# A change to a kernel

A Trainium2 kernel in raw Bass for eight cores. Each change is traced through the code before it is run; then its result is given, and at the end why.

## The inputs

The reference program's inputs, by name, type and shape, before any split over the cores:

~~~text
x: float32 [128, 64, 256]
adj: float32 [64, 64]
L0_gnn_Wg0: float32 [256, 256]
L0_gnn_bg0: float32 [256]
L0_gnn_Wg1: float32 [256, 256]
L0_gnn_bg1: float32 [256]
L0_gnn_Wih: float32 [4, 1024, 256]
L0_gnn_Whh: float32 [4, 1024, 256]
L0_gnn_bih: float32 [4, 1024]
L0_gnn_bhh: float32 [4, 1024]
L1_gnn_W1: float32 [256, 512]
L1_gnn_W2: float32 [512, 1024]
L1_gnn_W3: float32 [1024, 256]
L2_gnn_W1: float32 [256, 128]
L2_gnn_b1: float32 [128]
L2_gnn_W2: float32 [128, 256]
L2_gnn_b2: float32 [256]
L3_gnn_W_lin: float32 [256, 256]
L3_gnn_W_val: float32 [256, 256]
L3_gnn_a: float32 [4, 64]
L3_gnn_W_out: float32 [256, 256]
L3_gnn_src: int32 [512]
L3_gnn_dst: int32 [512]
~~~

## The kernel

This version passes the check below. Parts that the changes do not touch are left out, as marked.

~~~python
from contextlib import ExitStack
import concourse.bass as bass
from concourse import mybir
ALU = mybir.AluOpType
ACT = mybir.ActivationFunctionType
F32 = mybir.dt.float32
BF16 = mybir.dt.bfloat16
F32R = mybir.dt.float32r
I32 = mybir.dt.int32
AX_X = mybir.AxisListType.X
CORES = 8
BATCH, T, D = 128 // CORES, 64, 256
P = 128
GB = BATCH
GT = GB * T
TILES = GT // P
HALF = TILES // 2
HN = HALF * P
EDGES = 512
HEADS = 4
CH = EDGES // P
ROWS = GB * HEADS
BANK = 512
# ... lines 24 to 26 left out
SECTIONS = 24
MID = T // 2
NARROWINGS = 3
# ... lines 30 to 41 stand in the diff
def col(ap):
    return ap.rearrange("p (n o) -> p n o", o=1)
def lstm_units():
# ... lines 45 to 51 left out
UNIT_AT = {u: n for n, u in enumerate(UNITS)}
FORGETS = [sum(1 for x in UNITS[:n] if x[2] > 0) for n in range(NU + 1)]
AX, H1, Y0, H2, RANK = 0, 2, 4, 6, 8
# ... lines 55 to 64 stand in the diff
S2U = ZZ + 1
W2U = S2U + 8
B2U = W2U + 1
# ... lines 68 to 71 left out
XWQU = XW1U + 2
HID = XWQU + 2
SEEDS = (H1, H1 + 1, H2, H2 + 1, X2, X2 + 1, HID)
SLOTS = 3
# ... lines 76 to 99 left out
class Semaphores:
    def __init__(self, ctx, nc):
        def sem(name):
            return ctx.enter_context(nc.semaphore(name))
# ... lines 104 to 107 left out
        self.lstm_in, self.w1_in = sem("lstm_weights_in"), sem("layer1_weights_in")
        self.centre_made, self.parts_sb, self.wa_sb = sem("centring_made"), sem("weighted_queries_sb"), sem("head_sums_sb")
        self.edges_in, self.w23_in = sem("edges_in"), sem("layers23_weights_in")
        self.made, self.blocks_made, self.bias_made = sem("iotas_made"), sem("blocks_made"), sem("lstm_bias_made")
# ... lines 112 to 116 left out
        self.filled, self.emptied = sem("psum_filled"), sem("psum_emptied")
# ... lines 118 to 120 left out
        self.pool_own = sem("pool_own")
        self.mean_sb, self.sq_sb, self.scale_sb = sem("mean_sb"), sem("squares_sb"), sem("scale_sb")
        self.norm_sb = [sem("first_half_normed"), sem("second_half_normed")]
# ... lines 124 to 134 left out
        N = T
# ... lines 136 to 146 left out
        self.YT = sb("b_yt", [P, 2, GT])
# ... lines 148 to 150 left out
        self.ecol = sb("b_ecol", [P, 2, CH])
# ... lines 152 to 173 left out
        N = T
        self.pidx_i, self.iota_i = sb("pidx_i", [P, P], I32), sb("iota_i", [P, P], I32)
        self.pidx, self.iota = sb("pidx", [P, P]), sb("iota", [P, P])
        self.ones = sb("ones", [N, P])
# ... lines 178 to 187 left out
def layers_0_1(nc, dram, keep):
    N = T
    with ExitStack() as ctx:
        def sb(name, shape, dt=F32):
            return ctx.enter_context(nc.sbuf_tensor(name, shape, dt))
        S = Semaphores(ctx, nc)
        ps = keep["ps"]
        ident, E, X, lstm_w = keep["ident"], keep["edges"], keep["X"], keep["lstm_w"]
        hh = Householder(sb)
        adj, adjT = sb("adj_sb", [N, N]), sb("adjT_sb", [P, N])
        bda, bdw = sb("bd_adjT", [P, P]), sb("bd_wT", [P, P])
# ... lines 199 to 219 left out
        WXT = lstm_w[:, 12288:14336].rearrange("p (c n) -> p c n", c=2)
# ... lines 221 to 225 left out
        sums, sumsq, nmean = (sb(n, [P, TILES]) for n in ("row_sums", "row_squares", "neg_mean"))
        var, rstd, shift = (sb(n, [P, TILES]) for n in ("row_var", "row_rstd", "row_shift"))
        tri = Tridiagonal(sb)
        E6, E7 = ps[:, 6, :], ps[:, 7, :]
        def banks(unit):
            b = 2 * (unit % SLOTS)
            return ps[:, b:b + 2, :]
# ... lines 233 to 237 left out
        def _(sp):
# ... lines 239 to 243 left out
            for h in range(2):
                quarter = slice(HALF * h, HALF * h + HALF // 2)
                sp.dma_start(X[:, quarter, :], x_rows[:, quarter, :]).then_inc(S.x_in[h], 16)
# ... lines 247 to 257 left out
            for tile, name in ((W1, "L1_W1"), (W2, "L1_W2"), (W3, "L1_W3")):
                sp.dma_start(tile[:, :, :], dram[name].rearrange(by_rows, p=P)).then_inc(S.w1_in, 16)
# ... lines 260 to 282 left out
        def _(pool):
            g = nc.gpsimd
            g.iota(hh.pidx_i[:, :], pattern=[[0, P]], base=0, channel_multiplier=1).then_inc(S.made, 1)
            g.iota(hh.iota_i[:, :], pattern=[[1, P]], base=0, channel_multiplier=0).then_inc(S.made, 1)
            g.memset(hh.mhalf_pow[:, :], -0.5).then_inc(S.made, 1)
            g.memset(hh.ones[:, :], 1.0).then_inc(S.made, 1)
# ... lines 289 to 291 left out
            g.iota(E.node_i[:, :], pattern=[[0, 1]], base=0, channel_multiplier=1).then_inc(S.made, 1)
            g.iota(E.col_i[:, :], pattern=[[0, 2], [1, N]], base=0, channel_multiplier=0).then_inc(S.made, 1)
            g.iota(E.pos_i[:, :], pattern=[[1, EDGES]], base=0, channel_multiplier=0).then_inc(S.made, 1)
            g.iota(E.key_i[:, :], pattern=[[P, CH]], base=0, channel_multiplier=1).then_inc(S.made, 1)
# ... lines 296 to 311 left out
            node, src_f, dst_f, ecol = E.node, E.src_f, E.dst_f, E.ecol
# ... lines 313 to 329 left out
            pool.wait_ge(S.emptied, RANK + 1)
# ... lines 331 to 353 left out
            g.tensor_scalar(CENTRE[:, 0, :], ident[:, :], -1.0 / D, None, ALU.add).then_inc(S.centre_made, 1)
            g.memset(CENTRE[:, 1, :], -1.0 / D).then_inc(S.centre_made, 1)
            def layer_norm(half_at, n):
                first, second = slice(0, HALF), slice(HALF, TILES)
                def mean(t, unit):
                    pool.wait_ge(S.emptied, unit + 1)
                    g.tensor_scalar(nmean[:, t], sums[:, t], -1.0 / D, None, ALU.mult).then_inc(S.mean_sb, 1)
                def root(t, k):
                    pool.wait_ge(S.sq_sb, k)
                    chain(g.tensor_scalar(var[:, t], sumsq[:, t], 1.0 / D, LN_EPS, ALU.mult, ALU.add))
                    chain(g.tensor_tensor(rstd[:, t], var[:, t], E.mhalf[:, :], ALU.pow))
# ... lines 365 to 367 left out
                    mean(second, half_at + 1)
                else:
                    mean(second, half_at + 1)
# ... lines 371 to 378 stand in the diff
                    pool.wait_ge(S.filled, XTU + 2)
                    for q in range(HALF, TILES):
                        g.tensor_scalar(X[:, q, :], X[:, q, :], nmean[:, q:q + 1], rstd[:, q:q + 1], ALU.add, ALU.mult)
            layer_norm(TOK, 0)
            pool.wait_ge(S.emptied, COLS + 1)
# ... lines 384 to 387 left out
            pool.wait_ge(S.emptied, AA + 1)
            g.tensor_tensor(E.ES[0:N, :], E.ES[0:N, :], E.SRC[0:N, :], ALU.mult).then_inc(S.z_in, 1)
            pool.wait_ge(S.emptied, WCU + 1)
# ... lines 391 to 402 left out
            pool.wait_ge(S.emptied, XW1U + 2)
            chain(g.tensor_tensor(E.XWa[:, :, :], E.XWa[:, :, :], col(rstd[:, :]).to_broadcast([P, TILES, HEADS]), ALU.mult))
        @block.tensor
        def _(pe):
            def eigen_matmuls():
# ... lines 408 to 423 left out
                nc.tensor.transpose(E7[0:N, 128:128 + P], hh.M[:, :], ident[:, :]).then_inc(S.tr_out, 1)
                yield SETUP_COLS
                for it in range(1 + NARROWINGS):
# ... lines 427 to 429 left out
                    if it == 0:
                        yield POINT_COLS
                        pe.wait_ge(S.points_in, 1)
                        mm(E7[:, 448:449], tri.left_of[:, :], tri.one[:, :], start=True, stop=True).then_inc(S.points_out, 1)
                    yield PASS_COLS[it] if it < NARROWINGS else LAST_COLS
                pe.wait_ge(S.tr_in, 2)
                mm(E7[0:N, 320:384], hh.ones[:, 0:N], hh.DG[:, :], start=True, stop=True).then_inc(S.tr_out, 1)
                yield FACTOR_COLS
                pe.wait_ge(S.tr_in, 3)
                mm(E7[:, 384:448], keep["bd_UT"][:, :], tri.QP[:, :], start=True, stop=True).then_inc(S.tr_out, 1)
                yield SWAP_COLS
                pe.wait_ge(S.tr_in, 4)
                mm(E7[0:N, 448:512], ident[:, N:P], tri.ZP[:, :], start=True, stop=True).then_inc(S.tr_out, 1)
                yield SIGN_COLS
                pe.wait_ge(S.tr_in, 5)
                mm(E7[0:N, 128:128 + P], tri.Zs[:, :], tri.pair_sum[0:N, :], start=True, stop=True).then_inc(S.tr_out, 1)
                yield OUT_COLS
                pe.wait_ge(S.tr_in, 6)
# ... lines 448 to 454 stand in the diff
                    n *= size
# ... lines 456 to 462 stand in the diff
                    return nc.tensor.matmul(out[:, part:n], lhsT, high, **flags)
                ins = nc.tensor.matmul(out, lhsT, rhs, **flags)
                left[0] -= n
# ... lines 466 to 471 stand in the diff
            def slot(unit):
                if unit >= SLOTS:
                    pe.wait_ge(S.emptied, unit - SLOTS + 1)
                return banks(unit)
            def open_for_seed(unit, opened=S.opened):
                any_16 = hh.ones[:, :].bitcast(BF16)
                for c in range(2):
# ... lines 479 to 484 stand in the diff
                        last = mm(out[:, c, t * P:(t + 1) * P], src[:, tok + t, chunk * P:(chunk + 1) * P], mat[:, :],
                                  start=first, stop=(first or t == HALF - 1))
                return last
# ... lines 488 to 490 left out
            nc.tensor.matmul(E6[:, 0:N], hh.ones[:, :], adjT[0:N, :], start=True, stop=True)\
                .then_inc(S.rowsum_ps, 1)
            pe.wait_ge(S.blocks_made, 1)
# ... lines 494 to 500 stand in the diff
            mix_nodes(slot(AX + 1), X, range(2), bda, True, HALF).then_inc(S.filled, 1)
            open_for_seed(H1 + 1)
            pe.wait_ge(S.w0_in, 32)
            for h in range(2):
                out = slot(H1 + h)
                pe.wait_ge(S.emptied, AX + h + 1)
                pe.wait_ge(S.seeded, h + 1)
                for oc in range(2):
                    for kc in range(2):
                        last = mm(out[:, oc, :], Wg0[:, kc, oc * P:(oc + 1) * P], AXT[:, kc, h * HN:(h + 1) * HN],
                                  start=False, stop=(kc == 1))
                last.then_inc(S.filled, 1)
            for h in range(2):
                out = slot(Y0 + h)
                pe.wait_ge(S.emptied, H1 + h + 1)
# ... lines 516 to 522 left out
            for h in range(2):
                out = slot(H2 + h)
                pe.wait_ge(S.emptied, Y0 + h + 1)
                pe.wait_ge(S.seeded, 2 + h + 1)
                last = mix_nodes(out, Y, range(2), bda, False, 4 * h)
                last.then_inc(S.filled, 1)
            out = slot(RANK)
            pe.wait_ge(S.smaller_sb, CH)
            for c in range(CH):
                for k in range(CH):
# ... lines 533 to 542 stand in the diff
                src = HT if p == 1 else HB
                gates = (0, 1, 3) if step == 0 else (0, 1, 2, 3)
                wide = {0: 0, 1: 2, 2: 1, 3: 3}
                def part(fc, weights, rhs, first, final):
# ... lines 547 to 553 left out
                if (p, step) == (MAX_SKIP, 0):
                    slot(LSTM + u + 1)
                    for half, done in enumerate((UNIT_AT[(3, 0, 2, 1)] + 1, windows_done(p, tile))):
                        pe.wait_ge(S.h_sb, done)
                        cols = slice(half * P, half * P + P)
# ... lines 559 to 569 left out
                if (p, tile) == (1, 2):
                    pe.wait_ge(S.emptied, H2 + 2)
                if step == 0 and windows_done(p, tile):
                    pe.wait_ge(S.h_sb, windows_done(p, tile))
                for fc in range(2):
                    slot(LSTM + u + fc)
                    last = part(fc, Wih[:, p - 1], lambda kc: windows(src, kc, p, tile, step), True, step == 0)
                    if step == 0:
                        last.then_inc(S.filled, 1)
                if step > 0:
                    pe.wait_ge(S.h_sb, UNIT_AT[(p, tile, step - 1, 1)] + 1)
# ... lines 581 to 587 stand in the diff
                    mm(out[:, j, :], ident[:, :], X[:, 4 * h + 2 * j:4 * h + 2 * j + 2, :], start=True, stop=False)
            pe.wait_ge(S.h_sb, NU)
            pe.wait_ge(S.kept_sb, 2)
            for h in range(2):
                out = banks(TOK + h)
                for j in range(2):
                    for t in range(2):
                        for fc in range(2):
                            tok = (4 * h + 2 * j + t) * P
                            last = mm(out[:, j, t * D + fc * P:t * D + (fc + 1) * P], HF[:, fc, tok:tok + P],
                                      ident[:, :], start=False, stop=(t == 1 and fc == 1))
                last.then_inc(S.filled, 1)
            out = slot(SORT)
            pe.wait_ge(S.place_sb, CH)
            for q in range(2):
                for c in range(CH):
# ... lines 604 to 623 stand in the diff
            for c in range(2):
                for at, w in ((0, slice(Q_AT, V_AT)), (D, slice(0, HIDDEN))):
                    for kc in range(2):
                        mm(out[:, c, at:at + w.stop - w.start], CENTRE[:, (kc + c) % 2, :], E.W[:, kc, w],
# ... lines 628 to 637 stand in the diff
                            last = mm(out[:, t, :], WXT[:, kc, tok:tok + P], W1[:, kc, :], start=(kc == 0),
                                      stop=(kc == 1))
                    last.then_inc(S.filled, 1)
            pe.wait_ge(S.dst_made, 1)
            mm(slot(AA)[0:N, 0, :], E.adjT[:, :], E.DST[0:N, :], start=True, stop=True).then_inc(S.filled, 1)
            for h in range(2):
                for j in range(2):
                    out = slot(WSU + 2 * h + j)
                    pe.wait_ge(S.emptied, S1U + 2 * h + 2)
                    mix_nodes(out, S1, range(2 * j, 2 * j + 2), bdw, True, 4 * h).then_inc(S.filled, 1)
            pe.wait_ge(S.z_in, 1)
            mm(slot(ZZ)[:, 0, :], hh.ones[:, :], E.ES[0:N, :], start=True, stop=True).then_inc(S.filled, 1)
            for h in range(2):
                for j in range(4):
                    out = slot(S2U + 4 * h + j)
                    pe.wait_ge(S.emptied, WSU + 2 * h + 2)
# ... lines 654 to 659 left out
            for unit, left_side in ((W2U, lambda kc: W2T[:, kc, :]),
                                    (B2U, lambda kc: E.b2_col[:, kc:kc + 1].to_broadcast([P, P]))):
                out = slot(unit)
                if unit == W2U:
                    pe.wait_ge(S.emptied, WCU + 1)
# ... lines 665 to 669 left out
            for h in range(2):
                out = slot(Y3 + h)
                pe.wait_ge(S.emptied, S2U + 4 * h + 4)
# ... lines 673 to 678 left out
            for h in range(2):
                out = slot(X2 + h)
                pe.wait_ge(S.emptied, Y3 + h + 1)
                pe.wait_ge(S.seeded, 4 + h + 1)
                for j in range(2):
                    t = 4 * h + 2 * j
                    last = mm(out[:, j, :], bdw[:, :], Y1[:, t:t + 2, :], start=False, stop=True)
                last.then_inc(S.filled, 1)
            for h in range(2):
                out = slot(XTU + h)
# ... lines 689 to 696 stand in the diff
                    last = mm(out, XT[:, kc, (4 * h + t) * P:(4 * h + t + 1) * P], w[:, kc, :], start=(kc == 0),
                              stop=(kc == 1))
                return last
            for h in range(2):
                out = slot(XW1U + h)
                pe.wait_ge(S.emptied, XTU + h + 1)
                for t in range(HALF):
# ... lines 704 to 706 left out
            for h in range(2):
                out = slot(XWQU + h)
                for t in range(HALF):
# ... lines 710 to 725 left out
        def _(act):
# ... lines 727 to 729 left out
            for h in range(2):
                quarter = slice(HALF * h + HALF // 2, HALF * h + HALF)
                act.dma_start(X[:, quarter, :], x_rows[:, quarter, :]).then_inc(S.x_in[h], 16)
# ... lines 733 to 735 left out
            def empty(unit, out, func):
                act.wait_ge(S.filled, unit + 1)
                a(out, banks(unit), func).then_inc(S.emptied, 1)
            def by_tiles(unit):
                return banks(unit).rearrange("p b (t n) -> p (b t) n", n=D)
            def norm_sums(unit, half):
# ... lines 742 to 745 left out
                last.then_inc(S.emptied, 1)
            def norm_squares(half):
                act.wait_ge(S.mean_sb, half + 1)
# ... lines 749 to 752 left out
            def norm_scale(half):
                act.wait_ge(S.scale_sb, half // 2 + 1)
                t0 = (half % 2) * HALF
                for t in range(t0, t0 + HALF):
                    last = a(X[:, t, :], X[:, t, :], ACT.Identity, bias=shift[:, t:t + 1], scale=rstd[:, t:t + 1])
                last.then_inc(S.norm_sb[1], 1)
# ... lines 759 to 770 left out
            a(rowsum[:, :], E6[:, 0:N], ACT.Copy).then_inc(S.rowsum_sb, 1)
# ... lines 772 to 784 left out
            for h in range(2):
                act.wait_ge(S.filled, H2 + h + 1)
                for nodes in (slice(0, T),) if h == 0 else (slice(0, MID), slice(MID, T)):
# ... lines 788 to 790 left out
                    last.then_inc(S.emptied if nodes.stop == T else S.first_nodes_sb, 1)
            act.wait_ge(S.filled, RANK + 1)
            a(E.rank[:, :], banks(RANK)[:, 0, 0:CH], ACT.Copy).then_inc(S.emptied, 1)
            act.wait_ge(S.bias_made, 1)
            for u, (p, tile, step, fc) in enumerate(UNITS):
# ... lines 796 to 806 left out
                gate(3, 3, ACT.Sigmoid).then_inc(S.emptied, 1)
                act.wait_ge(S.c_sb, u + 1)
                a(GATE[:, (LSTM + u) % SLOTS, 1, 0:n], C[:, tile % 2, fc, 0:n], ACT.Tanh).then_inc(S.tanh_sb, 1)
                if (p, step) == (MAX_SKIP, 1):
                    act.wait_ge(S.h_sb, windows_done(MAX_SKIP, 0))
                    a(HF[:, fc, :].rearrange("q (b w s) -> q b w s", w=T // MAX_SKIP, s=MAX_SKIP)[:, :, :, 0:MAX_SKIP - 1],
                      HB[:, fc, :].rearrange("q (w s b) -> q b w s", s=MAX_SKIP, b=GB)[:, :, :, 0:MAX_SKIP - 1],
                      ACT.Copy).then_inc(S.kept_sb, 1)
            norm_sums(TOK, 0)
# ... lines 816 to 832 stand in the diff
            act.wait_ge(S.filled, AA + 1)
            a(E.ES[0:N, :], banks(AA)[0:N, 0, :], ACT.Copy).then_inc(S.emptied, 1)
            for h in range(2):
                for j in range(2):
                    empty(WSU + 2 * h + j, WS[:, h, 2 * j:2 * j + 2, :], ACT.Copy)
            act.wait_ge(S.filled, ZZ + 1)
            a(E.LOGA[:, :], banks(ZZ)[:, 0, :], ACT.Ln, bias=E.eps[:, 0:1]).then_inc(S.emptied, 1)
            for h in range(2):
                for j in range(4):
                    empty(S2U + 4 * h + j, S2[:, h, 2 * j:2 * j + 2, :], ACT.Relu)
                if h == 0:
                    act.wait_ge(S.parts_sb, 1)
                    for c in range(2):
                        for head in range(HEADS):
                            d = slice(head * D // HEADS, (head + 1) * D // HEADS)
                            last = a(PARTS[:, c, d], PARTS[:, c, d], ACT.Copy, scale=0.2, accum_out=E.W[:, c, A_AT + head:A_AT + head + 1])
                    last.then_inc(S.wa_sb, 1)
# ... lines 850 to 856 stand in the diff
                if h == 0:
                    act.wait_ge(S.norm_sb[1], 1)
                    seed_residual(X2 + 1, 1)
            norm_sums(X2, 2)
            norm_sums(X2 + 1, 3)
            empty(XTU, XT[:, :, 0:HN], ACT.Copy)
            norm_squares(2)
            empty(XTU + 1, XT[:, :, HN:GT], ACT.Copy)
            norm_squares(3)
            def scaled(unit, out, h):
                act.wait_ge(S.filled, unit + 1)
                for t in range(HALF if h == 0 else HALF // 2):
                    last = a(out[:, 4 * h + t, :], by_tiles(unit)[:, t, :], ACT.Copy, scale=rstd[:, 4 * h + t:4 * h + t + 1])
                return last
            for h in range(2):
                if h == 0:
                    act.wait_ge(S.norm_sb[0], 2)
                else:
                    act.wait_ge(S.scale_sb, 2)
                act.wait_ge(S.filled, XW1U + h + 1)
                for t in range(4 * h, 4 * h + 4):
                    at = t % 2 * Q_AT
                    a(XW1[:, t, :], banks(XW1U + h)[:, t % HALF // 2, at:at + HIDDEN], ACT.Copy, scale=rstd[:, t:t + 1])
                a(E.XWa[:, 4 * h:4 * h + 4, :].rearrange("p (b t) h -> p b t h", b=2),
                  banks(XW1U + h)[:, :, 0:2 * Q_AT].rearrange("p b (t n) -> p b t n", n=Q_AT)[:, :, :, A_AT:Q_AT],
                  ACT.Copy).then_inc(S.emptied, 1)
            scaled(XWQU, XWQ, 0).then_inc(S.emptied, 1)
            act.wait_ge(S.opened, SEEDS.index(HID) + 1)
            a(banks(HID).rearrange("p b (t n) -> p (b t) n", n=HIDDEN),
              E.b1[:, :].rearrange("p (o n) -> p o n", o=1).to_broadcast([P, TILES, HIDDEN]), ACT.Copy)
            scaled(XWQU + 1, XWQ, 1).then_inc(S.emptied, 1)
        @block.vector
        def _(dve):
# ... lines 890 to 897 left out
            def link(ins, wait=True):
                t = tick(ins)
                if wait:
                    after(t)
            M, V, U, R, sc, above = hh.M, hh.V, hh.U, hh.R, hh.sc, hh.above
            pidx, iota = hh.pidx, hh.iota
# ... lines 904 to 906 left out
            link(v.tensor_copy(pidx[:, :], hh.pidx_i[:, :]), wait=False)
# ... lines 908 to 923 left out
            last.then_inc(S.blocks_made, 1)
# ... lines 925 to 938 left out
            last.then_inc(S.blocks_made, 1)
# ... lines 940 to 954 left out
            def constants():
                for half in range(2):
                    r = slice(half * N, half * N + N)
                    yield tick(v.tensor_copy(tri.pair_sum[r, :].rearrange("p (b n) -> p b n", n=N),
                                             ident[r, r].rearrange("p (o n) -> p o n", o=1).to_broadcast([N, 2, N])))
# ... lines 960 to 965 left out
                yield tick(v.tensor_scalar(tri.steps[:, :], iota[:, 0:SECTIONS], 1.0, None, ALU.add))
                yield tick(v.scalar_tensor_tensor(tri.all_steps[:, :], tri.lane[:, :].to_broadcast([P, SECTIONS]),
                                                  float(SECTIONS), tri.steps[:, :], ALU.mult, ALU.add))
                yield tick(v.tensor_tensor(tri.right[:, :], iota[0:N, 0:N], pidx[0:N, 0:N], ALU.subtract))
                yield tick(v.tensor_scalar(tri.right[:, :], tri.right[:, :], -1.0, None, ALU.is_equal))
            made = constants()
# ... lines 972 to 983 stand in the diff
def reflect(nc, dve, S, hh, ident, E7, row_and_x, tick, after, k):
    N = T
    v = nc.vector
# ... lines 987 to 989 left out
    mx, xrow = E7[:, 0:N], E7[:, N:2 * N]
    alpha = xrow[:, first:at]
    guess, root2, root4, vcol, tu = (E7[:, q:q + 1] for q in range(REFLECT_AT, REFLECT_AT + 5))
    U = E7[:, REFLECT_AT + N:REFLECT_AT + 2 * N]
    one_hot = E7[:, REFLECT_AT + 2 * N + first:REFLECT_AT + 2 * N + at]
# ... lines 995 to 1055 left out
class Tridiagonal:
    def __init__(self, sb):
        N = T
# ... lines 1059 to 1066 left out
        self.lam, self.steps, self.rc, self.cnt = (sb(n, [P, SECTIONS]) for n in ("lam", "steps", "rc", "cnt"))
        self.all_steps = sb("all_steps", [P, SECTIONS])
        self.st = sb("st", [P, 64])
        place = sb("points_then_pivots", [P, 16 * N])
        self.found = place[:, 0:N * SECTIONS // 2].rearrange("p (n s) -> p n s", n=N)
# ... lines 1072 to 1075 left out
                               for q in range(2))
        self.QP6, self.product = (place[0:N, 13 * N + 6 * q:13 * N + 6 * q + 6] for q in range(2))
        self.Z, self.Zs = sb("Z", [N, N]), sb("Zs", [N, N])
# ... lines 1079 to 1085 stand in the diff
    pair_sum, shifted, pivot, halves = tri.pair_sum, tri.shifted, tri.pivot, tri.halves
    lam, steps, rc, cnt, lane = tri.lam, tri.steps, tri.rc, tri.cnt, tri.lane[:, :]
    st_lanes = tri.st
# ... lines 1089 to 1092 left out
    v.tensor_tensor(hh.DG[:, :], hh.M[0:N, :], ident[0:N, 0:N], ALU.mult).then_inc(S.tr_in, 1)
    dve.wait_ge(S.tr_out, 1)
    tick(v.tensor_copy(E_all[:, 0:N - 1], E7[:, 2 * N - 2:N - 1:-1]))
    t_e = tick(v.tensor_copy(E_all[:, N - 1:N], E7[:, 2 * N - 1:2 * N]))
    t_d = tick(v.tensor_copy(D_[:, ::-1], E7[:, 0:N]))
# ... lines 1098 to 1130 left out
    def count(it, places):
# ... lines 1132 to 1152 left out
        t_inv = tick(v.reciprocal(rc[N:P, :], pivot[N:P, end, :]))
# ... lines 1154 to 1157 left out
        link(v.tensor_scalar(halves[N:P, 0, :], rc[N:P, :], nE2_end[N:P, MID - 1:MID], None, ALU.mult))
        v.tensor_scalar(halves[:, 0, :], halves[:, 0, :], 1e30, -1e30, ALU.min, ALU.max).then_inc(S.halves_in, 1)
        dve.wait_ge(S.halves_out, it + 1)
    def narrow(left):
        link(v.scalar_tensor_tensor(st[:, 0:1], left, st[:, 4:5], st[:, 0:1], ALU.mult, ALU.add), wait=False)
        link(v.tensor_scalar(st[:, 4:5], st[:, 4:5], 1.0 / (SECTIONS + 1), None, ALU.mult))
# ... lines 1164 to 1176 stand in the diff
    narrow(E7[:, 448:449])
    for it in range(1, 1 + NARROWINGS):
        count(it, steps)
        link(v.tensor_scalar(rc[:, :], meeting, 0.0, tri.lane_less[:, :], ALU.is_ge, ALU.add))
        link(v.tensor_tensor(cnt[:, :], under, rc[:, :], ALU.is_le))
        link(v.tensor_reduce(st[:, 5:6], cnt[:, :], AX_X, ALU.add))
        narrow(st[:, 5:6])
    lamc = st[:, 6:7]
    link(v.scalar_tensor_tensor(lamc, st[:, 4:5], 0.5 * (SECTIONS + 1), st[:, 0:1], ALU.mult, ALU.add))
    v.tensor_scalar(hh.DG[:, :], ident[0:N, 0:N], lamc[0:N], None, ALU.mult).then_inc(S.tr_in, 1)
# ... lines 1187 to 1192 left out
        last = start + way * (size - 1)
# ... lines 1194 to 1250 left out
    link(v.tensor_tensor(swap[:, :], pair_sum[:, :], ident[:, :], ALU.subtract), wait=False)
# ... lines 1252 to 1260 left out
    link(v.tensor_copy(tri.ZP[:, K:N], dlt[:, K:N]), wait=False)
# ... lines 1262 to 1274 left out
    link(v.memset(swap[:, :], 0.0), wait=False)
    after(t_inv)
    t_root = tick(v.scalar_tensor_tensor(root, inv, n2, guess, ALU.mult, ALU.add))
    link(v.memset(keep["bd_U"][:, :], 0.0), wait=False)
# ... lines 1279 to 1338 left out
    link(v.scalar_tensor_tensor(high, d_high, k47, leaf, ALU.mult, ALU.add))
    link(v.tensor_tensor(d_inner, low, high, ALU.subtract))
    link(v.scalar_tensor_tensor(inner, d_inner, low_side[:, 1:2], high, ALU.mult, ALU.add))
# ... lines 1342 to 1349 stand in the diff
        r = slice(half * N, half * N + N)
        link(v.tensor_copy(bdu[r, r], E7[r, 0:N]), wait=False)
        link(v.tensor_copy(bdut[r, r], E7[r, N:2 * N]), wait=(half == 1))
PIECES = [(15, -1, 16, 15), (16, 1, 16, 15), (31, -1, 32, 31), (32, 1, 32, 31), (47, -1, 16, 47), (48, 1, 16, 47)]
def layers_2_3(nc, dram, keep):
    N = T
# ... lines 1356 to 1358 left out
    SLOTS = (0, 2, 6)
    BUFFERS = len(SLOTS)
    with ExitStack() as ctx:
        def sb(name, shape, dt=F32):
            return ctx.enter_context(nc.sbuf_tensor(name, shape, dt))
        def sem(name):
            return ctx.enter_context(nc.semaphore(name))
        ps = keep["ps"]
        ident, bdu, bdut, X, E = keep["ident"], keep["bd_U"], keep["bd_UT"], keep["X"], keep["edges"]
        W2, b2, W2c, b2c, Wout, APAD, YT = E.W2, E.b2, E.W2c, E.b2c, E.Wout, E.APAD, E.YT
# ... lines 1369 to 1391 left out
        rstd, shift = sb("b_rstd", [P, TILES]), sb("b_shift", [P, TILES])
# ... lines 1393 to 1395 left out
        x3_ps, raw_sb, norm_sb, added_sb = sem("x3_ps"), sem("x3_raw_sb"), sem("x3_normed_sb"), sem("x3_added_sb")
# ... lines 1397 to 1412 left out
        stored, own, pool_own = sem("out_stored"), sem("b_dve_own"), sem("b_pool_own")
# ... lines 1414 to 1429 left out
        def _(pool):
            g = nc.gpsimd
            pool.wait_ge(sums_sb, 1)
            for k, (vector, x) in enumerate(((b2[:, :], X), (b2c[:, HEADS:], XWQ))):
                g.tensor_scalar(b2s[:, k, :], vector, sums[:, 0:1], None, ALU.mult).then_inc(pool_s, 1)
                pool.wait_ge(pool_s, k + 1)
                g.tensor_tensor(x[:, HALF:TILES, :], x[:, HALF:TILES, :],
                                b2s[:, k:k + 1, :].to_broadcast([P, HALF, D]), ALU.add).then_inc(biased_sb, 1)
# ... lines 1438 to 1443 left out
            for h in range(2):
                t = slice(4 * h, 4 * h + 4)
                pool.wait_ge(var_ready, h + 1)
                g.tensor_tensor(rstd[:, t], var[:, t], E.mhalf[:, :], ALU.pow).then_inc(rstd_ready, 1)
# ... lines 1448 to 1456 left out
            for t in range(TILES):
                pool.wait_ge(raw_sb, t // HALF + 1)
                g.tensor_scalar(XR[:, t, :], XR[:, t, :], mv[:, t, 0:1], rstd[:, t:t + 1], ALU.subtract, ALU.mult)\
                    .then_inc(norm_sb, 1)
            pool.wait_ge(at_sb, 1)
            for t in range(TILES + 5):
# ... lines 1463 to 1468 left out
                if t >= 5:
                    u = slice(t - 5, t - 4)
                    pool.wait_ge(var4_ready, t - 4)
                    g.tensor_tensor(rstd[:, u], var[:, u], E.mhalf[:, 0:1], ALU.pow).then_inc(pool_own, 1)
                    pool.wait_ge(pool_own, t - 4)
                    g.tensor_tensor(shift[:, u], mv[:, u, 0], rstd[:, u], ALU.mult).then_inc(rstd4_ready, 1)
        @block.tensor
        def _(pe):
# ... lines 1477 to 1510 left out
            def transposed(h, bank):
                pe.wait_ge(norm_sb, 4 * h + 4)
# ... lines 1513 to 1528 left out
            def pairs(b):
# ... lines 1530 to 1534 left out
                else:
                    pe.wait_ge(qx_in[t // HALF], 64)
# ... lines 1537 to 1547 left out
            def scores(b):
# ... lines 1549 to 1551 left out
                for part, R in enumerate((RH, RL)):
                    pe.wait_ge((relu_high_sb, relu_low_sb)[part], b + 1)
# ... lines 1554 to 1636 left out
        def _(act):
# ... lines 1638 to 1642 left out
            def copied(h, x, bank, done):
                act.wait_ge(opened, h + 1)
                act.wait_ge(biased_sb, h + 1)
                a(tiles_of(bank), x[:, HALF:TILES, :], ACT.Copy).then_inc(done, 1)
            for h in range(2):
                act.wait_ge(uh_ps, h + 1)
                a(UHT[:, h * HN:(h + 1) * HN], ps[:, HID_BANKS[1] + h, :], ACT.Copy).then_inc(uh_sb, 1)
            def raw(h):
                act.wait_ge(var_ready, h + 1)
                a(XR[:, 4 * h:4 * h + 4, :], tiles_of(X3_BANKS[h]), ACT.Copy).then_inc(raw_sb, 1)
            def queries(h):
                act.wait_ge(q_ps, 2 * h + 2)
                act.wait_ge(rstd_ready, h + 1)
                for t in range(HALF):
                    u = 4 * h + t
                    a(QH[:, u, :], tiles_of(Q_BANKS[h])[:, t, :], ACT.Copy, scale=rstd[:, u:u + 1]).then_inc(qh_sb, 1)
# ... lines 1659 to 1662 left out
            for b in range(GB):
# ... lines 1664 to 1669 left out
                slot = SLOTS[b % len(SLOTS)]
                a(RH[:, b % BUFFERS, :, :], ps[:, slot:slot + 2, :], ACT.Relu).then_inc(relu_high_sb, 1)
            act.wait_ge(score_ps, GB)
            a(ESL[:, :], ps[ROWS:2 * ROWS, 4, :], ACT.Copy).then_inc(low_score_sb, 1)
            for h in range(2):
                act.wait_ge(xv_ps, h + 1)
                bank = SLOTS[(GB - 3 + h) % len(SLOTS)]
                a(XRT[:, :, h * HN:(h + 1) * HN], ps[:, bank:bank + 2, :], ACT.Copy).then_inc(xv_sb, 1)
            a(warm[:, :], ident[0:1, 0:1], ACT.Exp)
            def values(h):
                act.wait_ge(val_ps, h + 1)
                a(VAL[:, 4 * h:4 * h + 4, :], tiles_of(2 * h), ACT.Copy).then_inc(val_sb, 1)
# ... lines 1682 to 1684 left out
            a(EXT[:, :, :], ps[:, 7, 0:CH * ROWS].rearrange("p (c r) -> p c r", c=CH), ACT.Copy).then_inc(ext_sb, 1)
            a(sources_ps, SRCT[:, :, :], ACT.Copy).then_inc(sources_in, 1)
# ... lines 1687 to 1713 left out
        def _(dve):
# ... lines 1715 to 1767 left out
            for b in range(GB):
# ... lines 1769 to 1773 left out
                slot = SLOTS[b % len(SLOTS)]
# ... lines 1775 to 1807 left out
            for t in range(TILES + 4):
# ... lines 1809 to 1813 left out
                if u >= 0:
                    dve.wait_ge(fin_ps, u + 1)
                    dve.wait_ge(norm_sb, u + 1)
# ... lines 1817 to 1833 left out
def build(nc, x, adj, adjT, Wg0, bg0, Wg1, bg1, WihT, WhhT, bih, bhh, L1_W1, L1_W2, L1_W3, L2_W1, L2_b1, L2_W2, L2_b2,
# ... lines 1835 to 1839 left out
    with ExitStack() as ctx:
        def sb(name, shape, dt=F32):
            return ctx.enter_context(nc.sbuf_tensor(name, shape, dt))
        keep = {n: sb(n, [P, P]) for n in ("ident", "bd_U", "bd_UT")}
        keep["X"] = sb("x", [P, TILES, D])
        keep["ps"] = ctx.enter_context(nc.psum_tensor("ps", [P, 8, BANK], F32))
# ... lines 1846 to 1879 left out
~~~

## The check

Each version is built for the chip and then run in the instruction-level simulator with its race detector on. The run must end, and the outputs must be finite and agree with the reference within bounds. A version can fail by a data race, a semaphore race, a deadlock, NaN or inf, wrong values, a read of memory that it has not written, or a refusal by the build. The simulator fills memory that was never written with NaN and refuses most reads of bytes that still belong to an earlier tile. The race detector takes semaphore waits and drains, with what follows from them, as order. Queue order serves between TensorE's matmuls and transposes, except in the row-tile case below; on another engine it does not order a compute instruction's write after an earlier compute instruction's read, whatever the distance. It also counts as data races, when nothing orders them, two engines on one PSUM bank and 32-partition quadrant, reads included; two matmuls from different row tiles of one tiling mode into one bank and quadrant; and two Pool instructions in which different Q7 cores both read or both write the same 16 partitions, the cores being counted from each operand's start partition. A wait on an engine's compute instruction covers its earlier compute instructions. Most reads of SBUF or PSUM bytes last written under another tensor's name are refused, padding included.

## Change 1, to the kernel above

~~~diff
--- before.py
+++ after.py
@@ -30,12 +30,14 @@
 REFLECTIONS = T - 2
 SQRT_MAGIC = 0x1FBB4F2E
 REFLECT_COLS = 1650
+FIRST_REFLECT_COLS = 1250
+RANK_COLS = 1300
 REFLECT_AT = 2 * T
-SETUP_COLS = 13800
-POINT_COLS = 3450
+SETUP_COLS = 16600
+POINT_COLS = 1750
 PASS_COLS = (12700, 13300, 13300)
 LAST_COLS = 1000
-FACTOR_COLS = 17000
+FACTOR_COLS = 17300
 SWAP_COLS = 1400
 SIGN_COLS = 4900
 OUT_COLS = 300
@@ -55,10 +57,10 @@
 LSTM = 9
 TOK = LSTM + NU
 SORT = TOK + 2
-WX = SORT + 1
-COLS = WX + 2
-WCU = COLS + 1
-S1U = WCU + 1
+WCU = SORT + 1
+COLS = WCU + 2
+WXU = (WCU + 1, WCU + 3)
+S1U = WCU + 4
 AA = S1U + 4
 WSU = AA + 1
 ZZ = WSU + 4
@@ -371,8 +373,8 @@
                     root(first, 2 * n + 1)
                     pool.wait_ge(S.filled, XTU + 1)
                 for q in range(HALF):
-                    last = g.tensor_scalar(X[:, q, :], X[:, q, :], nmean[:, q:q + 1], rstd[:, q:q + 1], ALU.add, ALU.mult)
-                last.then_inc(S.norm_sb[0], 1)
+                    g.tensor_scalar(X[:, q, :], X[:, q, :], nmean[:, q:q + 1], rstd[:, q:q + 1], ALU.add, ALU.mult)\
+                        .then_inc(S.norm_sb[0], 1)
                 root(second, 2 * n + 2)
                 g.tensor_tensor(shift[:, second], nmean[:, second], rstd[:, second], ALU.mult).then_inc(S.scale_sb, 1)
                 if n == 1:
@@ -448,7 +450,7 @@
                 mm(E7[:, 0:N], tri.QT2[:, :], tri.Z2[:, 0:N], start=True, stop=True)
                 mm(E7[:, N:2 * N], tri.Z2[:, :], tri.QT2[:, 0:N], start=True, stop=True).then_inc(S.tr_out, 1)
             eigen = eigen_matmuls()
-            left, lstm = [1 << 30], [False]
+            left, halving = [1 << 30], [False]
             def mm(out, lhsT, rhs, **flags):
                 n = 1
                 for size in rhs.shape[1:]:
@@ -456,7 +458,7 @@
                 outer = len(rhs.shape) == 3
                 w = rhs.shape[1] // 2
                 part = w * rhs.shape[2] if outer else w
-                if lstm[0] and n > P and left[0] <= part and not flags["start"]:
+                if halving[0] and n > P and left[0] <= part and not flags["start"]:
                     low, high = (rhs[:, 0:w, :], rhs[:, w:, :]) if outer else (rhs[:, 0:w], rhs[:, w:])
                     nc.tensor.matmul(out[:, 0:part], lhsT, low, start=False, stop=False)
                     left[0] = next(eigen, 1 << 30) - (n - part)
@@ -466,6 +468,10 @@
                 if left[0] <= 0:
                     left[0] = next(eigen, 1 << 30)
                 return ins
+            def due(cols):
+                left[0] -= cols
+                if left[0] <= 0:
+                    left[0] = next(eigen, 1 << 30)
             def serve(cols):
                 next(eigen)
                 left[0] = cols
@@ -479,6 +485,7 @@
                     last = nc.tensor.matmul(slot(unit)[:, c, :], any_16[:, 0:P], any_16[:, 0:1].to_broadcast([N, BANK]),
                                             start=True, stop=False)
                 last.then_inc(opened, 1)
+                due(BANK // 2)
             def mix_nodes(out, src, chunks, mat, first, tok):
                 for c, chunk in enumerate(chunks):
                     for t in range(HALF):
@@ -494,7 +501,8 @@
             pe.wait_ge(S.norm_in, 1)
             nc.tensor.matmul(E7[0:N, 0:N], hh.ones[:, 0:N], hh.DG[:, :], start=True, stop=True)
             nc.tensor.matmul(E7[0:N, N:2 * N], hh.SUP[:, :], hh.V[0:N, :], start=True, stop=True).then_inc(S.norm_ps, 1)
-            serve(REFLECT_COLS)
+            halving[0] = True
+            serve(FIRST_REFLECT_COLS)
             pe.wait_ge(S.x_in[0], 32)
             mix_nodes(slot(AX), X, range(2), bda, True, 0).then_inc(S.filled, 1)
             pe.wait_ge(S.x_in[1], 32)
@@ -533,10 +541,10 @@
                     last = nc.tensor.matmul(out[:, 0, c:c + 1], SMALLER[:, k, c * P:(c + 1) * P], E.one_16[:, :],
                                             start=(c == 0 and k == 0), stop=(c == CH - 1 and k == CH - 1))
             last.then_inc(S.filled, 1)
+            due(RANK_COLS)
             pe.wait_ge(S.lstm_in, 16 * (2 * MAX_SKIP - 1))
             pe.wait_ge(S.emptied, H2 + 1)
             pe.wait_ge(S.first_nodes_sb, 1)
-            lstm[0] = True
             for u in range(0, NU, 2):
                 p, tile, step, _ = UNITS[u]
                 n = width(p, tile)
@@ -581,7 +589,7 @@
                     for fc in range(2):
                         part(fc, Whh[:, p - 2], lambda kc: HS[:, (step - 1) % 2, tile, kc, 0:n], False, True)\
                             .then_inc(S.filled, 1)
-            lstm[0] = False
+            halving[0] = False
             for h in range(2):
                 out = slot(TOK + h)
                 for j in range(2):
@@ -604,20 +612,6 @@
                     last = mm(out[:, q, :], E.ecol_16[:, q, c:c + 1].to_broadcast([P, P]), PLACE[:, c, :],
                               start=(c == 0), stop=(c == CH - 1))
             last.then_inc(S.filled, 1)
-            pe.wait_ge(S.w1_in, 48)
-            pe.wait_ge(S.blocks_made, 2)
-            for h in range(2):
-                out = slot(WX + h)
-                pe.wait_ge(S.norm_sb[h], 1)
-                mix_nodes(out, X, range(2), bdw, True, 4 * h).then_inc(S.filled, 1)
-            out = slot(COLS)
-            pe.wait_ge(S.emptied, SORT + 1)
-            for q in range(2):
-                for c in range(CH):
-                    last = nc.tensor.matmul(out[:, 0, q * CH + c:q * CH + c + 1],
-                                            E.YT[0:1, 1, q * EDGES + c * P:q * EDGES + (c + 1) * P], hh.ones[0:1, 0:1],
-                                            start=(q == 0 and c == 0), stop=(q == 1 and c == CH - 1))
-            last.then_inc(S.filled, 1)
             pe.wait_ge(S.centre_made, 2)
             pe.wait_ge(S.w23_in, 16 * L23_DMAS)
             out = slot(WCU)
@@ -628,10 +622,29 @@
                            start=(kc == 0), stop=(kc == 1))
                 last = mm(out[:, c, D + HIDDEN:], E.W2[:, c * P:(c + 1) * P], ident[:, :], start=True, stop=True)
             last.then_inc(S.filled, 1)
+            pe.wait_ge(S.w1_in, 48)
+            pe.wait_ge(S.blocks_made, 2)
+            out = slot(WXU[0])
+            for t in range(HALF):
+                pe.wait_ge(S.norm_sb[0], t + 1)
+                for c in range(2):
+                    last = mm(out[:, c, t * P:(t + 1) * P], X[:, t, c * P:(c + 1) * P], bdw[:, :], start=True, stop=True)
+            last.then_inc(S.filled, 1)
+            out = slot(COLS)
+            pe.wait_ge(S.emptied, SORT + 1)
+            for q in range(2):
+                for c in range(CH):
+                    last = nc.tensor.matmul(out[:, 0, q * CH + c:q * CH + c + 1],
+                                            E.YT[0:1, 1, q * EDGES + c * P:q * EDGES + (c + 1) * P], hh.ones[0:1, 0:1],
+                                            start=(q == 0 and c == 0), stop=(q == 1 and c == CH - 1))
+            last.then_inc(S.filled, 1)
+            out = slot(WXU[1])
+            pe.wait_ge(S.norm_sb[1], 1)
+            mix_nodes(out, X, range(2), bdw, True, HALF).then_inc(S.filled, 1)
             for h in range(2):
                 for j in range(2):
                     out = slot(S1U + 2 * h + j)
-                    pe.wait_ge(S.emptied, WX + h + 1)
+                    pe.wait_ge(S.emptied, WXU[h] + 1)
                     for t in range(2):
                         tok = (4 * h + 2 * j + t) * P
                         for kc in range(2):
@@ -689,8 +702,9 @@
                 pe.wait_ge(S.emptied, X2 + h + 1)
                 for t in range(HALF):
                     for c in range(2):
-                        last = mm(out[:, c, t * P:(t + 1) * P], X[:, 4 * h + t, c * P:(c + 1) * P], ident[:, :],
-                                  start=True, stop=True)
+                        last = nc.tensor.transpose(out[:, c, t * P:(t + 1) * P], X[:, 4 * h + t, c * P:(c + 1) * P],
+                                                   ident[:, :])
+                        due(P // 2)
                 last.then_inc(S.filled, 1)
             def times(out, h, t, w):
                 for kc in range(2):
@@ -816,17 +830,17 @@
             norm_squares(0)
             norm_sums(TOK + 1, 1)
             norm_squares(1)
-            norm_scale(1)
             empty(SORT, E.YT[:, 1, :].rearrange("p (b e) -> p b e", b=2), ACT.Copy)
-            for h in range(2):
-                empty(WX + h, WXT[:, :, h * HN:(h + 1) * HN], ACT.Copy)
-            act.wait_ge(S.filled, COLS + 1)
-            a(E.ecol[:, :, :].rearrange("p q c -> p (q c)"), banks(COLS)[:, 0, 0:2 * CH], ACT.Copy)\
-                .then_inc(S.emptied, 1)
             act.wait_ge(S.filled, WCU + 1)
             for at, w in ((0, E.W[:, :, Q_AT:V_AT]), (D, E.W[:, :, 0:HIDDEN])):
                 a(w, banks(WCU)[:, :, at:at + w.shape[2]], ACT.Copy)
             a(W2T[:, :, :], banks(WCU)[:, :, D + HIDDEN:], ACT.Copy).then_inc(S.emptied, 1)
+            norm_scale(1)
+            empty(WXU[0], WXT[:, :, 0:HN], ACT.Copy)
+            act.wait_ge(S.filled, COLS + 1)
+            a(E.ecol[:, :, :].rearrange("p q c -> p (q c)"), banks(COLS)[:, 0, 0:2 * CH], ACT.Copy)\
+                .then_inc(S.emptied, 1)
+            empty(WXU[1], WXT[:, :, HN:2 * HN], ACT.Copy)
             for h in range(2):
                 for j in range(2):
                     empty(S1U + 2 * h + j, S1[:, 4 * h + 2 * j:4 * h + 2 * j + 2, :], ACT.Relu)
@@ -850,7 +864,7 @@
             for unit, out in ((W2U, E.W2c), (B2U, E.b2c)):
                 act.wait_ge(S.filled, unit + 1)
                 a(out[:, :], banks(unit)[:, 0, 0:V_AT - A_AT], ACT.Copy).then_inc(S.emptied, 1)
-            act.wait_ge(S.norm_sb[0], 1)
+            act.wait_ge(S.norm_sb[0], HALF)
             seed_residual(X2, 0)
             for h in range(2):
                 empty(Y3 + h, Y1[:, 4 * h:4 * h + 4, :], ACT.Copy)
@@ -972,12 +986,12 @@
             for k in range(REFLECTIONS):
                 next(made, None)
                 reflect(nc, dve, S, hh, ident, E7, ps[:, 6:8, :], tick, after, k)
-            tridiagonal_vectors(nc, dve, S, hh, tri, ident, E7, tick, after, link, keep)
-            dve.wait_ge(S.scale_sb, 2)
-            dve.wait_ge(S.filled, XWQU + 2)
-            for t in range(TILES - 2, TILES):
+            def last_query(t):
+                dve.wait_ge(S.scale_sb, 2)
+                dve.wait_ge(S.filled, XWQU + 2)
                 v.tensor_scalar(XWQ[:, t, :], banks(XWQU + 1)[:, 1, t % 2 * D:(t % 2 + 1) * D], rstd[:, t:t + 1], None,
                                 ALU.mult).then_inc(S.last_sb, 1)
+            tridiagonal_vectors(nc, dve, S, hh, tri, ident, E7, tick, after, link, keep, last_query)
 CONSTS = 12
 FIRST_CONSTS = 4
 L23_DMAS = 11 + 2 * HEADS
@@ -1079,7 +1093,7 @@
         self.BE, self.BC, self.BZ, self.BM = (sb(n, [N, 32, 6]) for n in ("BEc", "BCc", "BZc", "BMc"))
         self.zeros = sb("zeros", [N, MID - 1])
         self.QT2, self.Z2 = sb("QT2", [N, P]), sb("Z2", [N, P])
-def tridiagonal_vectors(nc, dve, S, hh, tri, ident, E7, tick, after, link, keep):
+def tridiagonal_vectors(nc, dve, S, hh, tri, ident, E7, tick, after, link, keep, last_query):
     N = T
     v = nc.vector
     D_, E_all, nE2_all, D_end, nE2_end = tri.D_, tri.E_all, tri.nE2_all, tri.D_end, tri.nE2_end
@@ -1164,13 +1178,13 @@
     meeting, under = E7[:, 256:256 + SECTIONS], E7[:, 256 + SECTIONS:256 + 2 * SECTIONS]
     count(0, tri.all_steps)
     link(v.tensor_scalar(rc[:, :], meeting, 0.0, None, ALU.is_lt))
-    link(v.tensor_tensor(cnt[:, :], rc[:, :], under, ALU.add))
     for half in range(2):
         r, q = slice(half * N, half * N + N), slice(half * SECTIONS // 2, (half + 1) * SECTIONS // 2)
-        link(v.tensor_tensor(tri.found[r, :, :], cnt[r, q].rearrange("p (o s) -> p o s", o=1)
-                             .to_broadcast([N, N, SECTIONS // 2]),
-                             hh.iota[r, 0:N].rearrange("p (n o) -> p n o", o=1).to_broadcast([N, N, SECTIONS // 2]),
-                             ALU.is_le), wait=(half == 1))
+        link(v.tensor_tensor(cnt[r, 0:SECTIONS // 2], rc[r, q], under[r, q], ALU.add), wait=(half == 1))
+    link(v.tensor_tensor(tri.found[:, :, :], cnt[:, 0:SECTIONS // 2].rearrange("p (o s) -> p o s", o=1)
+                         .to_broadcast([P, N, SECTIONS // 2]),
+                         hh.iota[:, 0:N].rearrange("p (n o) -> p n o", o=1).to_broadcast([P, N, SECTIONS // 2]),
+                         ALU.is_le))
     link(v.tensor_reduce(tri.left_of[:, 0:N], tri.found[:, :, :], AX_X, ALU.add))
     v.tensor_copy(tri.left_of[:, N:2 * N], tri.left_of[:, 0:N]).then_inc(S.points_in, 1)
     dve.wait_ge(S.points_out, 1)
@@ -1342,8 +1356,10 @@
     link(v.tensor_tensor(d_sign, s31, inner, ALU.subtract))
     link(v.scalar_tensor_tensor(sign, d_sign, k31, inner, ALU.mult, ALU.add))
     v.tensor_scalar(Zs[:, ::-1], Z[:, :], sign, None, ALU.mult).then_inc(S.tr_in, 1)
+    last_query(TILES - 2)
     dve.wait_ge(S.tr_out, 5)
     v.tensor_copy(Z2[:, :], E7[rows, 128:128 + P]).then_inc(S.tr_in, 1)
+    last_query(TILES - 1)
     dve.wait_ge(S.tr_out, 6)
     bdu, bdut = keep["bd_U"], keep["bd_UT"]
     for half in range(2):
~~~

### Trace

1. Hunks in order.
- Constants: column budgets for interleaving eigen work into the PE stream.
- Units: order becomes SORT, WCU, WXU[0], COLS, WXU[1], S1U.
- Pool `layer_norm`: `norm_sb[0]` incremented per tile, not once per half.
- PE: `lstm` renamed `halving`, switched on earlier at `serve(FIRST_REFLECT_COLS)`; new `due`, called in `open_for_seed`, RANK and XTU.
- PE: WCU moved before the mixing units; first mixing unit waits `norm_sb[0]` tile by tile; S1U waits `WXU[h] + 1`.
- PE: XTU uses `nc.tensor.transpose`.
- ACT: WCU emptied before `norm_scale(1)`; WXU and COLS follow.
- ACT: the `seed_residual(X2, 0)` wait becomes `HALF`.
- DVE: `last_query` passed into `tridiagonal_vectors`, called on both sides of the `tr_out` 5 wait; `cnt` and `found` reshaped.

2. Unit numbering. Old: WX = SORT+1, SORT+2, COLS = SORT+3, WCU = SORT+4, S1U = SORT+5. New: WCU = SORT+1, WXU = (SORT+2, SORT+4), COLS = SORT+3, S1U = SORT+5. PE fills SORT, WCU, WXU[0], COLS, WXU[1]. ACT increments `emptied` in that same order, with `norm_scale(1)` between WCU and WXU[0]. So a counter value still names the right unit, and `slot` still waits on the unit three back. The Pool's `emptied >= COLS + 1` keeps its old value.

3. Does the earlier WCU read unready data? PE waits `centre_made` 2 and `w23_in` in full before it. The Pool writes CENTRE before `layer_norm(TOK, 0)`, so that wait depends on no later unit. ACT writes back into `E.W` after `filled >= WCU + 1`, after the matmuls reading it. Any gate on the weight DMAs is in left-out lines. COLS reads `E.YT` after `emptied >= SORT + 1`. Nothing wrong in the printed lines.

4. WXU[0] loop. t=0 waits `norm_sb[0]` 1, t=1 waits 2, t=3 waits 4. In the first layer norm the Pool increments once after each of q=0..3, so each X tile is normalised before its read. A semaphore wait covers the Pool's writes to that tile on every Q7 core, since the GPSIMD page in the Trainium skill counts an instruction complete only when all eight cores have landed their data. WXU[1] waits `norm_sb[1]` 1, given by `norm_scale(1)`, which ACT reaches after WCU; WCU needs only PE work placed ahead of it. No cycle there.

5. The new counts of `norm_sb[0]` for every other waiter. The loop incrementing it is shared by both calls of `layer_norm`; the branch for n = 1 is visible through `root(first, 2 * n + 1)` and `wait_ge(S.filled, XTU + 1)`. Before the change the count was 1 after the first norm and 2 after the second. Now it is 4 after the first and 8 after the second. Waiters on ACT: `act.wait_ge(S.norm_sb[0], HALF)` before `seed_residual(X2, 0)` is 4, the end of the first norm's first half: correct. The other is in the XW1 loop, `if h == 0: act.wait_ge(S.norm_sb[0], 2)`. No hunk touches it. It used to mean that the second norm's first half was finished; now it is met by tile 1 of the first norm, long before.

6. What did that wait guard? For h = 0, t = 0..3, ACT runs `a(XW1[:, t, :], ..., scale=rstd[:, t:t + 1])`. Columns 0..3 of `rstd` are rewritten in the second norm by the Pool in `root(first, 3)`: `chain(g.tensor_tensor(rstd[:, t], var[:, t], E.mhalf[:, :], ALU.pow))`. Is there another path from that write to ACT's read?
- `norm_squares(3)` waits `mean_sb` 4. In the n = 1 branch the Pool issues `mean(second, half_at + 1)` and then `root(first, ...)`, so `mean_sb` 4 comes before the rstd write and orders nothing after it.
- `filled >= XW1U + 1`: PE's XW1U matmuls follow `emptied >= XTU + 1` and `slot` waits, all incremented by ACT; XTU waits `emptied >= X2 + h + 1`, also ACT. No printed Pool increment enters that chain; lines 704 to 706 lie inside the XW1U matmul loop, after its wait.
- `scale_sb` 2 is waited only for h = 1, after the h = 0 reads.
- `norm_sb[1]` 1 concerns the first norm.
So ACT's read and the Pool's write of `rstd[:, 0:4]` have no order. The architecture page says engines run in parallel and synchronise only through semaphores. This is a read-write race on SBUF, on every schedule, whichever side happens to be first.

7. `scaled(XWQU, XWQ, 0)` also reads `rstd[:, 0:4]`, but after the h = 1 wait on `scale_sb` 2. The Pool increments that after `root(second, 4)`, after `root(first, 3)`, so those reads are covered. The race is confined to the h = 0 XW1 copies.

8. `halving` earlier. H1 matmuls use 512-column 2-D rhs with `start=False`; the split writes `out[:, 0:part]` and `out[:, part:n]`, and the returned high half carries the increment. `mix_nodes` has n = P and is not split. Eigen matmuls go to E6/E7, outside the rotating banks 0..5. Sound.

9. `due` before `serve`: `left` starts at 1 << 30, so an early `open_for_seed` cannot advance `eigen`. `due` after a `last.then_inc` cannot detach an increment. XTU's transpose is fp32 into fp32 PSUM, the same product as with `ident`, and legal.

10. DVE bisection. Each half writes `cnt[r, 0:12]` from `rc[r, q]` and PSUM `under[r, q]`, one PSUM input, same start partition. The second `link` waits, covering the first. `found` is [P, 64, 12] and both inputs are broadcast to it. `cnt` columns 12..23 are rewritten in full by `narrow`'s loop before use there. Sound.

11. `last_query(TILES - 2)` makes DVE wait on `filled >= XWQU + 2` between `tr_in` 5 and `tr_in` 6. PE's eigen step waits `tr_in` 6 after OUT_COLS = 300 more columns. If PE reached that before filling XWQU+2, both would stop for ever. Where the budget lands depends on column totals and draining code in left-out lines, so this stays possible only. It would also fall later than the XW1 copies.

12. Weighing. The stale threshold `act.wait_ge(S.norm_sb[0], 2)` leaves the Pool's second `rstd[:, 0:4]` write and ACT's scale reads unordered on every schedule; the deadlock of step 11 is uncertain and later. If the old rstd were actually read, values would also be wrong, but the detector needs no such timing. The forecast is a data race between Pool and ACT on `rstd`.

Verdict before the run: it fails with a data race (chance of passing: 4 in 100).

### Result

The version failed with a data race.

~~~text
RaceCondition: Single-core race (core 0)
READ(row_rstd) without proper synchronization with prior op WRITE(row_rstd) which is Pool instruction #185, but this READ is only synchronized with Pool instructions through #183.
Prior Instruction I-448 :  PL TensorTensor wait:S[pool_own]>=68 out=[dt.float32@row_rstd_set:[[8, 128], [1, 4]]] in=[dt.float32@row_var_set:[[8, 128], [1, 4]], dt.float32@b_mhalf_set:[[4, 128], [1, 4]]] op=AluOpType.pow  update:S[pool_own]++1
Current Instruction I-2130 : ACT Activation wait:S[psum_filled]>=79 out=[dt.float32@lstm_weights_set+7168:[[14336, 128], [1, 128]]] in=[dt.float32@ps_set:[[4096, 128], [1, 128]], 0, dt.float32@row_rstd_set:[[8, 128], [1, 1]], 0] func=ActivationFunctionType.Copy 
~~~

## Trying a fix

Steps 5 and 6 found this fault: Pool #185 is the `pow` write of `row_rstd`, and ACT I-2130, at `psum_filled` >= 79, is the XW1 copy, covered only through #183. The stale `norm_sb[0]` threshold 2 becomes `2 * HALF`, the end of the second norm's first half.

~~~diff
--- before.py
+++ after.py
@@ -885,5 +885,5 @@
             for h in range(2):
                 if h == 0:
-                    act.wait_ge(S.norm_sb[0], 2)
+                    act.wait_ge(S.norm_sb[0], 2 * HALF)
                 else:
                     act.wait_ge(S.scale_sb, 2)
~~~

Count 8 arrives with the fourth tile of the second norm, after `root(first, 3)`, so every h = 0 read of `rstd` is ordered. It is the same event that count 2 marked before the change, and the Pool reaches it after `filled >= XTU + 1`, so the wait adds no cycle. The remaining risk is step 11: `last_query` may hold back `tr_in` 6 while PE waits for it. The column budgets look placed to avoid that, but left-out lines decide. Chance of passing: 87 in 100.

The patched version passed the check.

The run confirms that a wait for count 8 orders the copies and that no second fault shows; the patched version was not run on a chip. The patch cures the fault and keeps the increments per tile. It waits for the same event as before the change; `HALF + 1` would also follow the `pow`, so these reads of `rstd` do not need the full 8. The forecast's remark on column budgets guessed at left-out lines.

## Why change 1 failed

The rule is the check's own: between two engines only semaphore waits and drains, with what follows from them, are order. Before the change `layer_norm` raised `norm_sb[0]` once per call, after the `pow` on the Pool, so 2 protected these reads. The Trainium skill's architecture page calls unsynchronised access to one memory a real hazard, so a chip could scale by the first norm's `rstd`.

The trace in hindsight. The verdict before the run was right. Step 5 decided it, by recounting `norm_sb[0]` for the waiter that no hunk touches, and step 6 followed the count to the pair of accesses. Its point that `mean_sb` 4 comes before the write and orders nothing after it holds.

Steps 3 and 6 left the gates on the weight DMAs and lines 704 to 706 to unseen code. The reported race bears out that those lines supply no order for this read. Step 11 left a possible deadlock over `last_query(TILES - 2)` open. The patched version keeps both `last_query` calls and ran to its end, so that hang does not occur in the simulator. Its remark that such a hang would fall later than the XW1 copies, which step 12 repeats, does not follow from the printed lines: a wait for `tr_in` 6 that fell before the XW1U matmuls would have stopped PE ahead of the copies.

To carry over. When a change raises a semaphore more often per pass, as per tile instead of per half, recount the threshold of every waiter on it, including those that no hunk touches, in each later pass through the same loop.
